# A change to a kernel

A Trainium2 kernel in Tile for eight cores. Each change is traced through the code before it is run; then its result is given, and at the end why.

## The inputs

From the reference program:

~~~python
kernel_name = 'mk_decoder_preln_d1_seqx_r8_d90bc3'
~~~

The reference program's inputs, by name, type and shape, before any split over the cores:

~~~text
x: bfloat16 [64, 64, 128]
ctx_1024: bfloat16 [64, 64, 128]
L0_attn_W_DQ: bfloat16 [128, 32]
L0_attn_b_DQ: bfloat16 [32]
L0_attn_W_UQ: bfloat16 [32, 1024]
L0_attn_b_UQ: bfloat16 [1024]
L0_attn_W_DKV: bfloat16 [128, 32]
L0_attn_b_DKV: bfloat16 [32]
L0_attn_W_UK: bfloat16 [32, 1024]
L0_attn_b_UK: bfloat16 [1024]
L0_attn_W_UV: bfloat16 [32, 1024]
L0_attn_b_UV: bfloat16 [1024]
L0_attn_W_QR: bfloat16 [32, 256]
L0_attn_b_QR: bfloat16 [256]
L0_attn_W_KR: bfloat16 [128, 32]
L0_attn_b_KR: bfloat16 [32]
L0_attn_W_O: bfloat16 [1024, 128]
L0_attn_b_O: bfloat16 [128]
L0_xattn_Wg: bfloat16 [128, 8]
L0_xattn_bg: bfloat16 [8]
L0_xattn_W1: bfloat16 [8, 128, 512]
L0_xattn_b1: bfloat16 [8, 512]
L0_xattn_W2: bfloat16 [8, 512, 128]
L0_xattn_b2: bfloat16 [8, 128]
L0_ffn_gate_w: bfloat16 [32, 128]
L0_ffn_gate_bias: bfloat16 [32]
L0_ffn_w_gate: bfloat16 [32, 64, 128]
L0_ffn_w_up: bfloat16 [32, 64, 128]
L0_ffn_w_down: bfloat16 [32, 128, 64]
L0_ffn_sh_gate: bfloat16 [128, 128]
L0_ffn_sh_up: bfloat16 [128, 128]
L0_ffn_sh_down: bfloat16 [128, 128]
~~~

## The kernel

This version passes the check below.

~~~python
import math
from concourse import bass, mybir
from concourse.libnrt import PhysicalAddress, logical_to_physical_core_id, get_dma_mask_from_physical
BF = mybir.dt.bfloat16
HF = mybir.dt.float16
F32 = mybir.dt.float32
ALU = mybir.AluOpType
ACTF = mybir.ActivationFunctionType
AX = mybir.AxisListType
ET = mybir.EngineType
ROWS = (("core_a", "core_b", "hbm"), None, None)
NG = 2
TG = 512 // NG
JT = TG // 128
NB = TG // 64
NBP = NB // 2
PB = 64 // JT
def input_shard_spec():
    return {"x": ROWS, "ctx_1024": ROWS}
def bc(ap, dim, n):
    shape = list(ap.shape)
    shape[dim] = n
    return ap.broadcast_to(shape)
def kernel(tc, ins, outs):
    nc = tc.nc
    A = lambda n: ins["L0_attn_" + n]
    X = lambda n: ins["L0_xattn_" + n]
    F = lambda n: ins["L0_ffn_" + n]
    out = outs[0]
    xv = ins["x"][:].flatten_outer_dims().rearrange("(g p j) d -> g p j d", g=NG, p=128)
    cv = ins["ctx_1024"][:].flatten_outer_dims().rearrange("(g p j) d -> g p j d", g=NG, p=128)
    of = out[:].flatten_outer_dims().rearrange("(r g p j) d -> r g p j d", r=8, g=NG, p=128)
    sync, act, dve, pool, pe = nc.sync, nc.scalar, nc.vector, nc.gpsimd, nc.tensor
    with (
        tc.sbuf_pool(name="const", bufs=1) as cst,
        tc.sbuf_pool(name="work", bufs=2) as wk,
        tc.psum_pool(name="psum", bufs=6) as psp,
        tc.psum_pool(name="accp", bufs=2) as accp,
    ):
        idf = cst.tile([128, 128], F32, name="idf")
        idb = cst.tile([128, 128], BF, name="idb")
        idh = cst.tile([128, 128], HF, name="idh")
        pool.memset(idf[:], 0.0)
        pool.affine_select(out=idf[:], in_=idf[:], compare_op=ALU.not_equal, fill=1.0, base=0,
                           pattern=[[-1, 128]], channel_multiplier=1)
        dve.tensor_copy(idh[:], idf[:])
        dve.tensor_copy(idb[:], idf[:])
        ones = cst.tile([1, 512], BF, name="ones")
        dve.memset(ones[:], 1.0)
        kz = [cst.tile([128, 2, TG], HF, name=f"kz{g}") for g in range(NG)]
        cq = [cst.tile([33, TG], HF, name=f"cq{g}") for g in range(NG)]
        ckz = [cst.tile([128, NBP, 2, 32], HF, name=f"ckz{g}") for g in range(NG)]
        for g in range(NG):
            dve.memset(kz[g][64:128, 0, :], 0.0)
            dve.memset(kz[g][0:64, 1, :], 0.0)
            dve.memset(ckz[g][64:128, :, 0, :], 0.0)
            dve.memset(ckz[g][0:64, :, 1, :], 0.0)
            dve.memset(cq[g][32:33, :], 1.0)
        bones = cst.tile([128, 2, 32], BF, name="bones")
        dve.memset(bones[:], 0.0)
        dve.memset(bones[0:64, 0, :], 1.0)
        dve.memset(bones[64:128, 1, :], 1.0)
        x_sb = [cst.tile([128, JT, 128], BF, name=f"x{g}") for g in range(NG)]
        c_sb = [cst.tile([128, JT, 128], BF, name=f"c{g}") for g in range(NG)]
        for g in range(NG):
            sync.dma_start(out=x_sb[g][:], in_=xv[g])
        wcat = cst.tile([128, 4, 32], BF, name="wcat")
        wdq = cst.tile([128, 32], BF, name="wdq")
        act.dma_start(out=wcat[:, 0, :], in_=A("W_DKV")[:, :])
        act.dma_start(out=wcat[:, 1, :], in_=A("W_KR")[:, :])
        act.dma_start(out=wdq[:], in_=A("W_DQ")[:, :])
        act.preload_act_table_set("natural_log_exp_and_others")
        stack = cst.tile([98, 1024], BF, name="stack")
        sync.dma_start(out=stack[0:32, :], in_=A("W_UQ")[:, :])
        sync.dma_start(out=stack[33:65, :], in_=A("W_UK")[:, :])
        sync.dma_start(out=stack[65:97, :], in_=A("W_UV")[:, :])
        rowb = cst.tile([1, 160], BF, name="rowb")
        pool.dma_start(out=rowb[:, 0:32], in_=A("b_DKV")[:].unsqueeze(0))
        pool.dma_start(out=rowb[:, 32:64], in_=A("b_KR")[:].unsqueeze(0))
        pool.dma_start(out=rowb[:, 128:160], in_=A("b_DQ")[:].unsqueeze(0))
        pool.tensor_copy(wcat[:, 2:4, :], wcat[:, 0:2, :])
        pool.tensor_copy(rowb[:, 64:128], rowb[:, 0:64])
        sync.dma_start(out=stack[32:33, :], in_=A("b_UQ")[:].unsqueeze(0))
        sync.dma_start(out=stack[97:98, :], in_=A("b_UV")[:].unsqueeze(0))
        qr = cst.tile([33, 8, 32], BF, name="qr")
        sync.dma_start(out=qr[0:32], in_=A("W_QR")[:, :].rearrange("c (h r) -> c h r", h=8))
        sync.dma_start(out=qr[32:33], in_=A("b_QR")[:].rearrange("(o h r) -> o h r", o=1, h=8))
        for g in range(NG):
            sync.dma_start(out=c_sb[g][:], in_=cv[g])
        wg = cst.tile([128, 8], BF, name="wg")
        sync.dma_start(out=wg[:], in_=X("Wg")[:, :])
        bg = cst.tile([128, 8], BF, name="bg")
        sync.dma_start(out=bg[:], in_=bc(X("bg")[:].unsqueeze(0), 0, 128))
        wo = cst.tile([128, 8, 128], BF, name="wo")
        sync.dma_start(out=wo[:], in_=A("W_O")[:, :].rearrange("(h d) o -> d h o", h=8))
        bo = cst.tile([128, 128], BF, name="bo")
        sync.dma_start(out=bo[:], in_=bc(A("b_O")[:].unsqueeze(0), 0, 128))
        w1 = cst.tile([128, 8, 512], BF, name="w1")
        for q in range(2):
            sync.dma_start(out=w1[:, 4 * q:4 * q + 4, :], in_=X("W1")[4 * q:4 * q + 4].rearrange("e d f -> d e f"))
        b1 = cst.tile([128, 32], BF, name="b1")
        sync.dma_start(out=b1[:], in_=X("b1")[:, :].rearrange("e f -> (e f)").rearrange("(p k) -> p k", k=32))
        b2 = cst.tile([128, 128], BF, name="b2")
        sync.dma_start(out=b2[:], in_=bc(X("b2")[:, :].unsqueeze(1), 1, 16))
        w2 = cst.tile([128, 32, 128], BF, name="w2")
        w2v = X("W2")[:].rearrange("e f d -> (e f) d").rearrange("(p k) d -> p k d", k=32)
        for q in range(2):
            sync.dma_start(out=w2[:, 16 * q:16 * q + 16, :], in_=w2v[:, 16 * q:16 * q + 16, :])
        wgn = cst.tile([128, 17, 128], BF, name="wgn")
        wun = cst.tile([128, 17, 128], BF, name="wun")
        wdn = cst.tile([128, 17, 128], BF, name="wdn")
        gwn = cst.tile([32, 128], BF, name="gwn")
        sync.dma_start(out=gwn[:], in_=F("gate_w")[:, :])
        gb = cst.tile([128, 32], BF, name="gb")
        sync.dma_start(out=gb[:], in_=bc(F("gate_bias")[:].unsqueeze(0), 0, 128))
        for t, n, s in ((wgn, "w_gate", "sh_gate"), (wun, "w_up", "sh_up")):
            sync.dma_start(out=t[:, 0:16, :], in_=F(n)[:].rearrange("e i h -> (e i) h").rearrange("(p k) h -> p k h", k=16))
            sync.dma_start(out=t[:, 16, :], in_=F(s)[:, :])
        sync.dma_start(
            out=wdn[:, 0:16, :].rearrange("p k h -> p (k h)").rearrange("p (e i) -> p e i", e=32),
            in_=F("w_down")[:].rearrange("e h i -> h e i"))
        sync.dma_start(out=wdn[:, 16, :], in_=F("sh_down")[:, :])
        b1f = cst.tile([128, 32], F32, name="b1f")
        pool.tensor_copy(b1f[:], b1[:])
        b2s = cst.tile([128, 128], HF, name="b2s")
        pool.tensor_scalar(b2s[:], b2[:], 1.0 / 16.0, None, ALU.mult)
        def bank(dt=F32, n=512):
            return psp.tile([128, n], dt, name="ps")
        th = cst.tile([128, 8, 98], BF, name="th")
        gm = cst.tile([33, 8, 64], HF, name="gm")
        uvo = cst.tile([128, 2, 128], HF, name="uvo")
        y0 = cst.tile([128, 128], F32, name="y0")
        def fold():
            pt = bank(BF, 1024)
            ptv = pt[:, 0:784].rearrange("p (h c) -> p h c", h=8)
            for h in range(8):
                pe.transpose(ptv[:, h, :], stack[:, 128 * h:128 * h + 128], idb[0:98, 0:98])
            act.copy(th[:], ptv)
            pa = bank()
            for h in range(8):
                pe.matmul(pa[0:33, 32 * h:32 * h + 32], lhsT=th[:, h, 0:33], rhs=th[:, h, 33:65], start=True, stop=True)
            dve.tensor_copy(gm[:, :, 0:32], pa[0:33, 0:256].rearrange("p (h c) -> p h c", h=8))
            pool.tensor_copy(gm[:, :, 32:64], qr[:])
            pu = bank()
            for hh in range(2):
                for hp in range(4):
                    h = 2 * hp + hh
                    pe.matmul(pu[32 * hp:32 * hp + 32, 128 * hh:128 * hh + 128], lhsT=th[:, h, 65:97], rhs=wo[:, h, :],
                              start=True, stop=True, tile_position=(0, 32 * hp))
            act.copy(uvo[:], pu[:, 0:256].rearrange("p (a o) -> p a o", a=2))
            py = bank()
            for h in range(8):
                pe.matmul(py[:, 0:128], lhsT=bc(th[:, h, 97:98], 1, 128), rhs=wo[:, h, :], start=(h == 0), stop=(h == 7))
            dve.tensor_tensor(y0[:], py[:, 0:128], bo[:], ALU.add)
        def layernorm_T(g, src, name, batch_major):
            st = wk.tile([128, JT, 6], F32, name="st")
            mv = wk.tile([128, JT, 2], F32, name="mv")
            rs = wk.tile([128, JT], F32, name="rs")
            xh = wk.tile([128, JT, 128], HF, name="xh")
            for j in range(JT):
                dve.bn_stats(st[:, j, :], src[:, j, :])
            for j in range(JT):
                dve.bn_aggr(mv[:, j, :], st[:, j, :])
            act.activation(rs[:], mv[:, :, 1], ACTF.Ln, bias=1e-5)
            act.activation(rs[:], rs[:], ACTF.Exp, scale=-0.5)
            for j in range(JT):
                dve.tensor_scalar(xh[:, j, :], src[:, j, :], mv[:, j, 0:1], rs[:, j:j + 1], ALU.subtract, ALU.mult)
            pt = bank(HF, 1024)
            for j in range(JT):
                pe.transpose(pt[:, 128 * j:128 * j + 128], xh[:, j, :], idh[:])
            xT = wk.tile([128, TG], HF, name=name)
            if batch_major:
                act.copy(xT[:].rearrange("q (b j p) -> q j b p", b=NB, j=JT),
                         pt[:, 0:TG].rearrange("q (j b p) -> q j b p", j=JT, b=NB))
            else:
                act.copy(xT[:], pt[:, 0:TG])
            return xT
        c1 = [cst.tile([128, TG], HF, name=f"c1_{g}") for g in range(NG)]
        def ctx_gate(g):
            pt = bank(BF, 1024)
            for j in range(JT):
                pe.transpose(pt[:, 128 * j:128 * j + 128], c_sb[g][:, j, :], idb[:])
            cT = wk.tile([128, TG], BF, name="cT")
            dve.tensor_copy(cT[:], pt[:, 0:TG])
            pl = bank()
            for j in range(JT):
                pe.matmul(pl[:, 8 * j:8 * j + 8], lhsT=cT[:, 128 * j:128 * j + 128], rhs=wg[:], start=True, stop=True)
            lg = wk.tile([128, JT, 8], F32, name="lg")
            dve.tensor_tensor(lg[:], pl[:, 0:8 * JT].rearrange("p (j e) -> p j e", j=JT),
                              bc(bg[:].unsqueeze(1), 1, JT), ALU.add)
            m8 = wk.tile([128, JT, 8], F32, name="m8")
            for j in range(JT):
                dve.max(m8[:, j, :], lg[:, j, :])
            d = wk.tile([128, JT, 8], F32, name="gd")
            dve.tensor_tensor(d[:], lg[:], bc(m8[:, :, 0:1], 2, 8), ALU.subtract)
            act.activation(d[:], d[:], ACTF.Exp)
            sel = wk.tile([128, JT, 8], F32, name="gsel")
            dve.tensor_tensor(sel[:], lg[:], bc(m8[:, :, 1:2], 2, 8), ALU.is_ge)
            dve.tensor_tensor(d[:], d[:], sel[:], ALU.mult)
            sm = wk.tile([128, JT], F32, name="gsm")
            dve.tensor_reduce(sm[:], d[:], axis=AX.X, op=ALU.add)
            dve.reciprocal(sm[:], sm[:])
            dve.tensor_tensor(d[:], d[:], bc(sm[:].unsqueeze(2), 2, 8), ALU.mult)
            cw = wk.tile([128, JT * 8, 16], HF, name="cw")
            dve.tensor_copy(cw[:], bc(d[:].rearrange("p j e -> p (j e)").unsqueeze(2), 2, 16))
            pc = bank()
            for j in range(JT):
                pe.matmul(pc[:, 128 * j:128 * j + 128], lhsT=cw[:, 8 * j:8 * j + 8, :].rearrange("p e r -> p (e r)"), rhs=idh[:],
                          start=True, stop=True)
            act.copy(c1[g][:], pc[:, 0:TG])
        HPB = 512 // TG
        SC = 1.0 / math.sqrt(160.0)
        x1 = [cst.tile([128, JT, 128], F32, name=f"x1_{g}") for g in range(NG)]
        xpy = [cst.tile([128, JT, 128], F32, name=f"xpy{g}") for g in range(NG)]
        def attention(g, xT):
            pool.tensor_tensor(xpy[g][:], x_sb[g][:], bc(y0[:].unsqueeze(1), 1, JT), ALU.add)
            pk = bank()
            pe.matmul(pk[:, 0:TG], lhsT=wcat[:], rhs=xT[:], start=True, stop=False)
            pe.matmul(pk[:, 0:TG], lhsT=rowb[:, 0:128], rhs=ones[:, 0:TG], start=False, stop=True)
            pq = bank()
            pe.matmul(pq[0:32, 0:TG], lhsT=wdq[:], rhs=xT[:], start=True, stop=False)
            pe.matmul(pq[0:32, 0:TG], lhsT=rowb[:, 128:160], rhs=ones[:, 0:TG], start=False, stop=True)
            act.copy(cq[g][0:32, :], pq[0:32, 0:TG])
            dve.tensor_copy(kz[g][0:64, 0, :], pk[0:64, 0:TG])
            act.copy(kz[g][64:128, 1, :], pk[64:128, 0:TG])
            pn = bank()
            for bp in range(NBP):
                pe.matmul(pn[:, 32 * bp:32 * bp + 32], lhsT=xT[:, 128 * bp:128 * bp + 128], rhs=wcat[:, 0, :],
                          start=True, stop=False)
                pe.matmul(pn[:, 32 * bp:32 * bp + 32], lhsT=ones[:, 0:128], rhs=rowb[:, 0:32],
                          start=False, stop=True)
            pnv = pn[:, 0:32 * NBP].rearrange("p (b c) -> p b c", b=NBP)
            for b2 in range(2):
                r = slice(64 * b2, 64 * b2 + 64)
                dve.tensor_copy(ckz[g][r, :, b2, :], pnv[r])
            q = wk.tile([128, 4, TG], HF, name="q")
            for i in range(4 // HPB):
                ps = bank()
                for u in range(HPB):
                    hp = i * HPB + u
                    pe.matmul(ps[:, TG * u:TG * u + TG], lhsT=gm[:, 2 * hp:2 * hp + 2, :], rhs=cq[g][:], start=True, stop=True)
                o = q[:, i * HPB:(i + 1) * HPB, :]
                (act.copy if i % 2 else dve.tensor_copy)(o, ps[:].rearrange("p (u t) -> p u t", u=HPB))
            mx = wk.tile([128, NB, 4], BF, name="mx")
            for bp in range(NBP):
                ps = bank()
                psv = ps[:].rearrange("p (b h t) -> p b h t", b=2, h=4)
                for b2 in range(2):
                    b = 2 * bp + b2
                    for hp in range(4):
                        for hh in range(2):
                            pe.matmul(psv[64 * hh:64 * hh + 64, b2, hp, :], lhsT=q[:, hp, 64 * b:64 * b + 64],
                                      rhs=kz[g][:, hh, 64 * b:64 * b + 64], start=True, stop=True,
                                      tile_position=(0, 64 * hh))
                dve.tensor_reduce(mx[:, 2 * bp:2 * bp + 2, :], psv, axis=AX.X, op=ALU.max, negate=True)
            e = wk.tile([128, NBP, 4, 2, 64], BF, name="e")
            for bp in range(NBP):
                ps = bank()
                psv = ps[:].rearrange("p (h a s) -> p h a s", h=4, a=2)
                for b2 in range(2):
                    b = 2 * bp + b2
                    for hh in range(2):
                        pe.matmul(psv[64 * b2:64 * b2 + 64, :, hh, :], lhsT=kz[g][:, hh, 64 * b:64 * b + 64],
                                  rhs=q[:, :, 64 * b:64 * b + 64], start=(hh == 0), stop=False,
                                  tile_position=(0, 64 * b2), skip_group_check=True)
                for b2 in range(2):
                    for hp in range(4):
                        pe.matmul(ps[64 * b2:64 * b2 + 64, 128 * hp:128 * hp + 128],
                                  lhsT=bc(mx[:, 2 * bp + b2, hp:hp + 1], 1, 64), rhs=idb[:],
                                  start=False, stop=(hp == 3), tile_position=(0, 64 * b2), skip_group_check=True)
                act.activation(e[:, bp], psv, ACTF.Exp, scale=SC)
            zn = wk.tile([128, 2 * JT, NB, PB], HF, name="zn")
            for q4 in range(NB // 4):
                pz = bank()
                pzv = pz[:].rearrange("p (b a s) -> p b a s", b=4, a=2)
                for bb in range(4):
                    b = 4 * q4 + bb
                    for hp in range(4):
                        pe.matmul(pzv[32 * hp:32 * hp + 32, bb], lhsT=ckz[g][:, b // 2, b % 2, :],
                                  rhs=e[:, b // 2, hp], start=True, stop=True, tile_position=(0, 32 * hp))
                pr = bank()
                prv = pr[:].rearrange("p (b a s) -> p b a s", b=4, a=2)
                for bb in range(4):
                    b = 4 * q4 + bb
                    for hp in range(4):
                        pe.matmul(prv[32 * hp:32 * hp + 32, bb], lhsT=bones[:, b % 2, :],
                                  rhs=e[:, b // 2, hp], start=True, stop=True, tile_position=(0, 32 * hp))
                rb = wk.tile([128, 512], F32, name="rb")
                act.activation(rb[:], pr[:], ACTF.Ln)
                act.activation(rb[:], rb[:], ACTF.Exp, scale=-1.0)
                dve.tensor_tensor(zn[:, :, 4 * q4:4 * q4 + 4, :].rearrange("p c b t -> p b c t"),
                                  pz[:].rearrange("p (b c t) -> p b c t", b=4, c=2 * JT),
                                  rb[:].rearrange("p (b c t) -> p b c t", b=4, c=2 * JT), ALU.mult)
            pyy = bank()
            for j in range(JT):
                for hh in range(2):
                    pe.matmul(pyy[:, 128 * j:128 * j + 128], lhsT=zn[:, hh * JT + j].rearrange("p b t -> p (b t)"), rhs=uvo[:, hh, :],
                              start=(hh == 0), stop=(hh == 1))
            dve.tensor_tensor(x1[g][:], pyy[:, 0:TG].rearrange("p (j d) -> p j d", j=JT), xpy[g][:], ALU.add)
        x2 = [cst.tile([128, JT, 128], F32, name=f"x2_{g}") for g in range(NG)]
        w1v = w1[:].rearrange("d e (q k) -> d e q k", k=32)
        def moe1(g):
            xT = layernorm_T(g, x1[g], "xT2", False)
            acc = accp.tile([128, 512], F32, name="acc")
            for j in range(JT):
                pe.matmul(acc[:, 128 * j:128 * j + 128], lhsT=c1[g][:, 128 * j:128 * j + 128], rhs=b2s[:],
                          start=(j == 0), stop=False, skip_group_check=True)
            for k0 in range(0, 32, 2):
                ps = bank()
                hr = wk.tile([128, 2, TG], HF, name="hr", bufs=4)
                for u in range(2):
                    k = k0 + u
                    o = ps[:, TG * u:TG * u + TG]
                    pe.matmul(o, lhsT=w1v[:, :, :, k], rhs=xT[:], start=True, stop=True)
                    if k % 8 in (3, 6):
                        dve.tensor_scalar(hr[:, u, :], o, b1f[:, k:k + 1], 0.0, ALU.add, ALU.max)
                    else:
                        act.activation(hr[:, u, :], o, ACTF.Relu, bias=b1f[:, k:k + 1])
                hc = wk.tile([128, 2, TG], HF, name="hc", bufs=4)
                (pool if k0 % 8 == 4 else dve).tensor_tensor(hc[:], hr[:], bc(c1[g][:].unsqueeze(1), 1, 2), ALU.mult)
                for u in range(2):
                    k = k0 + u
                    for j in range(JT):
                        pe.matmul(acc[:, 128 * j:128 * j + 128], lhsT=hc[:, u, 128 * j:128 * j + 128], rhs=w2[:, k, :],
                                  start=False, stop=(k == 31), skip_group_check=True)
            dve.tensor_tensor(x2[g][:], acc[:, 0:TG].rearrange("p (j d) -> p j d", j=JT), x1[g][:], ALU.add)
        wgT = cst.tile([128, 17, 128], BF, name="wgT")
        wuT = cst.tile([128, 17, 128], BF, name="wuT")
        wdT = cst.tile([128, 17, 128], BF, name="wdT")
        gwT = cst.tile([128, 32], BF, name="gwT")
        def ffn_weights():
            pt = bank(BF, 1024)
            pe.transpose(pt[:, 0:32], gwn[:], idb[0:32, 0:32])
            dve.tensor_copy(gwT[:], pt[:, 0:32])
            for n, (src, dst) in enumerate(((wgn, wgT), (wun, wuT), (wdn, wdT))):
                for k0 in (0, 8, 16):
                    ks = range(k0, min(k0 + 8, 17))
                    pt = bank(BF, 1024)
                    for k in ks:
                        if n == 2 and k < 16:
                            i = src[:, 0:16, :].rearrange("p k h -> p (k h)").rearrange("p (c k) -> p c k", k=16)[:, :, k]
                        else:
                            i = src[:, k, :]
                        pe.transpose(pt[:, 128 * (k - k0):128 * (k - k0) + 128], i, idb[:])
                    m = len(ks)
                    (act.copy if n % 2 else dve.tensor_copy)(
                        dst[:, k0:k0 + m, :].rearrange("p k h -> p (k h)"), pt[:, 0:128 * m])
        ob = [cst.tile([128, JT, 128], BF, name=f"ob{g}") for g in range(NG)]
        xT3 = {}
        c2 = {}
        def router(g):
            xT = layernorm_T(g, x2[g], "xT3", False)
            pl = bank()
            for j in range(JT):
                pe.matmul(pl[:, 32 * j:32 * j + 32], lhsT=xT[:, 128 * j:128 * j + 128], rhs=gwT[:], start=True, stop=True)
            s = wk.tile([128, JT, 32], F32, name="rs_s")
            act.activation(s[:], pl[:, 0:32 * JT].rearrange("p (j e) -> p j e", j=JT), ACTF.Exp, scale=-1.0)
            dve.tensor_scalar(s[:], s[:], 1.0, None, ALU.add)
            dve.reciprocal(s[:], s[:])
            sb = wk.tile([128, JT, 32], F32, name="rs_b")
            dve.tensor_tensor(sb[:], s[:], bc(gb[:].unsqueeze(1), 1, JT), ALU.add)
            pr = sb[:].rearrange("p j (h two) -> p (j h) two", two=2)
            m = wk.tile([128, JT * 16], F32, name="rs_m")
            s2 = wk.tile([128, JT * 16], F32, name="rs_s2")
            dve.tensor_tensor(m[:], pr[:, :, 0], pr[:, :, 1], ALU.max)
            dve.tensor_tensor(s2[:], pr[:, :, 0], pr[:, :, 1], ALU.add)
            mv_ = m[:].rearrange("p (g two) -> p g two", two=2)
            sv_ = s2[:].rearrange("p (g two) -> p g two", two=2)
            g1 = wk.tile([128, JT, 8], F32, name="rs_g1")
            g2 = wk.tile([128, JT, 8], F32, name="rs_g2")
            fl = lambda t: t[:].rearrange("p j e -> p (j e)")
            dve.tensor_tensor(fl(g1), mv_[:, :, 0], mv_[:, :, 1], ALU.add)
            dve.tensor_tensor(fl(g2), sv_[:, :, 0], sv_[:, :, 1], ALU.max)
            dve.tensor_tensor(g1[:], g1[:], g2[:], ALU.max)
            m8 = wk.tile([128, JT, 8], F32, name="rs_m8")
            for j in range(JT):
                dve.max(m8[:, j, :], g1[:, j, :])
            gk = wk.tile([128, JT, 8], F32, name="rs_gk")
            dve.tensor_tensor(gk[:], g1[:], bc(m8[:, :, 3:4], 2, 8), ALU.is_ge)
            mk = wk.tile([128, JT, 32], F32, name="rs_mk")
            dve.tensor_tensor(mk[:].rearrange("p j (g f) -> p (j g) f", f=4), sb[:].rearrange("p j (g f) -> p (j g) f", f=4),
                              bc(fl(gk).unsqueeze(2), 2, 4), ALU.mult)
            t8 = wk.tile([128, JT, 8], F32, name="rs_t8")
            mr = wk.tile([128, JT, 32], F32, name="rs_mr")
            for j in range(JT):
                dve.max(t8[:, j, :], mk[:, j, :])
                dve.match_replace(mr[:, j, :], t8[:, j, :], mk[:, j, :], -1e30)
            w = wk.tile([128, JT, 32], F32, name="rs_w")
            dve.scalar_tensor_tensor(w[:], mr[:], -1e29, s[:], ALU.is_lt, ALU.mult)
            sm = wk.tile([128, JT], F32, name="rs_sm")
            dve.tensor_reduce(sm[:], w[:], axis=AX.X, op=ALU.add)
            dve.tensor_scalar(sm[:], sm[:], 1e-20, 0.4, ALU.add, ALU.mult)
            dve.reciprocal(sm[:], sm[:])
            dve.tensor_tensor(w[:], w[:], bc(sm[:].unsqueeze(2), 2, 32), ALU.mult)
            cw = wk.tile([128, JT * 32, 4], BF, name="rs_cw")
            dve.tensor_copy(cw[:], bc(w[:].rearrange("p j e -> p (j e)").unsqueeze(2), 2, 4))
            pc = bank()
            for j in range(JT):
                pe.matmul(pc[:, 128 * j:128 * j + 128], lhsT=cw[:, 32 * j:32 * j + 32, :].rearrange("p e r -> p (e r)"), rhs=idb[:],
                          start=True, stop=True)
            c2[g] = cst.tile([128, TG], BF, name=f"c2_{g}")
            dve.tensor_copy(c2[g][:], pc[:, 0:TG])
            xT3[g] = xT
        def moe2(g):
            xT = xT3[g]
            acc = accp.tile([128, 512], F32, name="acc")
            groups = [(16,)] + [(k, k + 1) for k in range(0, 16, 2)]
            for n, ks in enumerate(groups):
                m = len(ks) * TG
                pg = bank()
                pu = bank()
                for t, wT in ((pg, wgT), (pu, wuT)):
                    for u, k in enumerate(ks):
                        pe.matmul(t[:, TG * u:TG * u + TG], lhsT=wT[:, k, :], rhs=xT[:], start=True, stop=True)
                sg = wk.tile([128, 2 * TG], BF, name="sg", bufs=4)
                act.activation(sg[:, 0:m], pg[:, 0:m], ACTF.Silu)
                hu = wk.tile([128, 2 * TG], BF, name="hu", bufs=4)
                dve.tensor_tensor(hu[:, 0:m], pu[:, 0:m], sg[:, 0:m], ALU.mult)
                if n > 0:
                    hd = wk.tile([128, 2 * TG], BF, name="hd", bufs=4)
                    (pool if n % 2 else dve).tensor_tensor(
                        hd[:].rearrange("p (u t) -> p u t", u=2), hu[:].rearrange("p (u t) -> p u t", u=2),
                        bc(c2[g][:].unsqueeze(1), 1, 2), ALU.mult)
                else:
                    hd = hu
                for u, k in enumerate(ks):
                    for j in range(JT):
                        pe.matmul(acc[:, 128 * j:128 * j + 128], lhsT=hd[:, TG * u + 128 * j:TG * u + 128 * j + 128],
                                  rhs=wdT[:, k, :], start=(n == 0 and j == 0), stop=(n == 8), skip_group_check=True)
            dve.tensor_tensor(ob[g][:], acc[:, 0:TG].rearrange("p (j d) -> p j d", j=JT), x2[g][:], ALU.add)
        every = cst.tile([128, 8, NG, JT, 128], BF, name="every")
        with tc.collective(replica_groups=[list(range(8))], shared_outs=[every[:]], sems=NG) as cc:
            xT1 = [layernorm_T(g, x_sb[g], f"xT1_{g}", True) for g in range(NG)]
            fold()
            for g in range(NG):
                attention(g, xT1[g])
            for g in range(NG):
                ctx_gate(g)
            ffn_weights()
            for g in range(NG):
                moe1(g)
                router(g)
            for g in range(NG):
                moe2(g)
            for arm in tc.SwitchCoreId([ET.Pool, ET.SP], n=128):
                rank = arm.logical % 8
                phys = lambda r: logical_to_physical_core_id(arm.logical - rank + r, arm.node_id_4)
                root = phys(0)
                if rank == 0:
                    inc = sum(bin(get_dma_mask_from_physical(phys(r), root)).count("1") for r in range(1, 8))
                    for g in range(NG):
                        sync.dma_start(out=of[0, g], in_=ob[g][:])
                    cc.wait_entry_barrier(synchronizes=[every[:]])
                    for g in range(NG):
                        cc.wait_inc(cc.sems[g], inc, acquire=[every[:, :, g]])
                        sync.dma_start(out=of[1:8, g].rearrange("r p j d -> p r j d"), in_=every[:, 1:8, g])
                else:
                    pa = PhysicalAddress.from_phys(root, node_id=arm.node_id_4)
                    for g in range(NG):
                        cc.remote_dma(every[:, rank, g], ob[g][:], remote_sem=cc.sems[g], pid=pa.pnc, routing_id=pa.rid,
                                      dma_engine_mask=get_dma_mask_from_physical(arm.pa.phys, root))
~~~

## The check

Each version is built for the chip and then run in the instruction-level simulator with its race detector on. The run must end, and the outputs must be finite and agree with the reference within bounds. A version can fail by a data race, a semaphore race, a deadlock, NaN or inf, wrong values, a read of memory that it has not written, or a refusal by the build. The simulator fills memory that was never written with NaN and refuses most reads of bytes that still belong to an earlier tile. Tile gives a tile its slot at its first write; tiles of one tag take their slots in the order in which the code first writes them, while other ready work may be reordered; a deadlock over slots is found when the kernel is built. The race detector takes semaphore waits and drains, with what follows from them, as order. Queue order serves between TensorE's matmuls and transposes, except in the row-tile case below; on another engine it does not order a compute instruction's write after an earlier compute instruction's read, whatever the distance. It also counts as data races, when nothing orders them, two engines on one PSUM bank and 32-partition quadrant, reads included; two matmuls from different row tiles of one tiling mode into one bank and quadrant; and two Pool instructions in which different Q7 cores both read or both write the same 16 partitions, the cores being counted from each operand's start partition. A wait on an engine's compute instruction covers its earlier compute instructions. Most reads of SBUF or PSUM bytes last written under another tensor's name are refused, padding included.

## Change 1, to the kernel above

~~~diff
--- before.py
+++ after.py
@@ -37,15 +37,13 @@
         tc.psum_pool(name="psum", bufs=6) as psp,
         tc.psum_pool(name="accp", bufs=2) as accp,
     ):
-        idf = cst.tile([128, 128], F32, name="idf")
         idb = cst.tile([128, 128], BF, name="idb")
         idh = cst.tile([128, 128], HF, name="idh")
-        pool.memset(idf[:], 0.0)
-        pool.affine_select(out=idf[:], in_=idf[:], compare_op=ALU.not_equal, fill=1.0, base=0,
-                           pattern=[[-1, 128]], channel_multiplier=1)
-        dve.tensor_copy(idh[:], idf[:])
-        dve.tensor_copy(idb[:], idf[:])
-        ones = cst.tile([1, 512], BF, name="ones")
+        for t in (idh, idb):
+            dve.memset(t[:], 0.0)
+            pool.affine_select(out=t[:], in_=t[:], compare_op=ALU.not_equal, fill=1.0, base=0,
+                               pattern=[[-1, 128]], channel_multiplier=1)
+        ones = cst.tile([1, 256], BF, name="ones")
         dve.memset(ones[:], 1.0)
         kz = [cst.tile([128, 2, TG], HF, name=f"kz{g}") for g in range(NG)]
         cq = [cst.tile([33, TG], HF, name=f"cq{g}") for g in range(NG)]
@@ -86,15 +84,21 @@
         sync.dma_start(out=qr[0:32], in_=A("W_QR")[:, :].rearrange("c (h r) -> c h r", h=8))
         sync.dma_start(out=qr[32:33], in_=A("b_QR")[:].rearrange("(o h r) -> o h r", o=1, h=8))
         for g in range(NG):
-            sync.dma_start(out=c_sb[g][:], in_=cv[g])
+            act.dma_start(out=c_sb[g][:], in_=cv[g])
         wg = cst.tile([128, 8], BF, name="wg")
-        sync.dma_start(out=wg[:], in_=X("Wg")[:, :])
+        act.dma_start(out=wg[:], in_=X("Wg")[:, :])
         bg = cst.tile([128, 8], BF, name="bg")
-        sync.dma_start(out=bg[:], in_=bc(X("bg")[:].unsqueeze(0), 0, 128))
+        pool.dma_start(out=bg[:], in_=bc(X("bg")[:].unsqueeze(0), 0, 128))
         wo = cst.tile([128, 8, 128], BF, name="wo")
         sync.dma_start(out=wo[:], in_=A("W_O")[:, :].rearrange("(h d) o -> d h o", h=8))
         bo = cst.tile([128, 128], BF, name="bo")
         sync.dma_start(out=bo[:], in_=bc(A("b_O")[:].unsqueeze(0), 0, 128))
+        wgn = cst.tile([128, 17, 128], BF, name="wgn")
+        wun = cst.tile([128, 17, 128], BF, name="wun")
+        wdn = cst.tile([128, 17, 128], BF, name="wdn")
+        for t, n, s in ((wgn, "w_gate", "sh_gate"), (wun, "w_up", "sh_up")):
+            sync.dma_start(out=t[:, 0:16, :], in_=F(n)[:].rearrange("e i h -> (e i) h").rearrange("(p k) h -> p k h", k=16))
+            sync.dma_start(out=t[:, 16, :], in_=F(s)[:, :])
         w1 = cst.tile([128, 8, 512], BF, name="w1")
         for q in range(2):
             sync.dma_start(out=w1[:, 4 * q:4 * q + 4, :], in_=X("W1")[4 * q:4 * q + 4].rearrange("e d f -> d e f"))
@@ -106,16 +110,10 @@
         w2v = X("W2")[:].rearrange("e f d -> (e f) d").rearrange("(p k) d -> p k d", k=32)
         for q in range(2):
             sync.dma_start(out=w2[:, 16 * q:16 * q + 16, :], in_=w2v[:, 16 * q:16 * q + 16, :])
-        wgn = cst.tile([128, 17, 128], BF, name="wgn")
-        wun = cst.tile([128, 17, 128], BF, name="wun")
-        wdn = cst.tile([128, 17, 128], BF, name="wdn")
         gwn = cst.tile([32, 128], BF, name="gwn")
         sync.dma_start(out=gwn[:], in_=F("gate_w")[:, :])
         gb = cst.tile([128, 32], BF, name="gb")
         sync.dma_start(out=gb[:], in_=bc(F("gate_bias")[:].unsqueeze(0), 0, 128))
-        for t, n, s in ((wgn, "w_gate", "sh_gate"), (wun, "w_up", "sh_up")):
-            sync.dma_start(out=t[:, 0:16, :], in_=F(n)[:].rearrange("e i h -> (e i) h").rearrange("(p k) h -> p k h", k=16))
-            sync.dma_start(out=t[:, 16, :], in_=F(s)[:, :])
         sync.dma_start(
             out=wdn[:, 0:16, :].rearrange("p k h -> p (k h)").rearrange("p (e i) -> p e i", e=32),
             in_=F("w_down")[:].rearrange("e h i -> h e i"))
@@ -141,6 +139,7 @@
                 pe.matmul(pa[0:33, 32 * h:32 * h + 32], lhsT=th[:, h, 0:33], rhs=th[:, h, 33:65], start=True, stop=True)
             dve.tensor_copy(gm[:, :, 0:32], pa[0:33, 0:256].rearrange("p (h c) -> p h c", h=8))
             pool.tensor_copy(gm[:, :, 32:64], qr[:])
+        def fold2():
             pu = bank()
             for hh in range(2):
                 for hp in range(4):
@@ -152,7 +151,8 @@
             for h in range(8):
                 pe.matmul(py[:, 0:128], lhsT=bc(th[:, h, 97:98], 1, 128), rhs=wo[:, h, :], start=(h == 0), stop=(h == 7))
             dve.tensor_tensor(y0[:], py[:, 0:128], bo[:], ALU.add)
-        def layernorm_T(g, src, name, batch_major):
+        xT1, xT2, xT3 = ([cst.tile([128, TG], HF, name=f"xT{i}_{g}") for g in range(NG)] for i in (1, 2, 3))
+        def layernorm_T(g, src, dst, batch_major=False, on_pool=False):
             st = wk.tile([128, JT, 6], F32, name="st")
             mv = wk.tile([128, JT, 2], F32, name="mv")
             rs = wk.tile([128, JT], F32, name="rs")
@@ -161,20 +161,25 @@
                 dve.bn_stats(st[:, j, :], src[:, j, :])
             for j in range(JT):
                 dve.bn_aggr(mv[:, j, :], st[:, j, :])
-            act.activation(rs[:], mv[:, :, 1], ACTF.Ln, bias=1e-5)
-            act.activation(rs[:], rs[:], ACTF.Exp, scale=-0.5)
+            if on_pool:
+                pool.tensor_scalar(rs[:], mv[:, :, 1], 1e-5, -0.5, ALU.add, ALU.pow)
+            else:
+                act.activation(rs[:], mv[:, :, 1], ACTF.Ln, bias=1e-5)
+                act.activation(rs[:], rs[:], ACTF.Exp, scale=-0.5)
+            yield
             for j in range(JT):
                 dve.tensor_scalar(xh[:, j, :], src[:, j, :], mv[:, j, 0:1], rs[:, j:j + 1], ALU.subtract, ALU.mult)
             pt = bank(HF, 1024)
             for j in range(JT):
                 pe.transpose(pt[:, 128 * j:128 * j + 128], xh[:, j, :], idh[:])
-            xT = wk.tile([128, TG], HF, name=name)
+            yield
+            xT = dst[g]
             if batch_major:
                 act.copy(xT[:].rearrange("q (b j p) -> q j b p", b=NB, j=JT),
                          pt[:, 0:TG].rearrange("q (j b p) -> q j b p", j=JT, b=NB))
             else:
                 act.copy(xT[:], pt[:, 0:TG])
-            return xT
+            yield
         c1 = [cst.tile([128, TG], HF, name=f"c1_{g}") for g in range(NG)]
         def ctx_gate(g):
             pt = bank(BF, 1024)
@@ -182,6 +187,7 @@
                 pe.transpose(pt[:, 128 * j:128 * j + 128], c_sb[g][:, j, :], idb[:])
             cT = wk.tile([128, TG], BF, name="cT")
             dve.tensor_copy(cT[:], pt[:, 0:TG])
+            yield
             pl = bank()
             for j in range(JT):
                 pe.matmul(pl[:, 8 * j:8 * j + 8], lhsT=cT[:, 128 * j:128 * j + 128], rhs=wg[:], start=True, stop=True)
@@ -201,6 +207,7 @@
             dve.tensor_reduce(sm[:], d[:], axis=AX.X, op=ALU.add)
             dve.reciprocal(sm[:], sm[:])
             dve.tensor_tensor(d[:], d[:], bc(sm[:].unsqueeze(2), 2, 8), ALU.mult)
+            yield
             cw = wk.tile([128, JT * 8, 16], HF, name="cw")
             dve.tensor_copy(cw[:], bc(d[:].rearrange("p j e -> p (j e)").unsqueeze(2), 2, 16))
             pc = bank()
@@ -208,12 +215,13 @@
                 pe.matmul(pc[:, 128 * j:128 * j + 128], lhsT=cw[:, 8 * j:8 * j + 8, :].rearrange("p e r -> p (e r)"), rhs=idh[:],
                           start=True, stop=True)
             act.copy(c1[g][:], pc[:, 0:TG])
+            yield
         HPB = 512 // TG
         SC = 1.0 / math.sqrt(160.0)
         x1 = [cst.tile([128, JT, 128], F32, name=f"x1_{g}") for g in range(NG)]
         xpy = [cst.tile([128, JT, 128], F32, name=f"xpy{g}") for g in range(NG)]
-        def attention(g, xT):
-            pool.tensor_tensor(xpy[g][:], x_sb[g][:], bc(y0[:].unsqueeze(1), 1, JT), ALU.add)
+        def attention(g):
+            xT = xT1[g]
             pk = bank()
             pe.matmul(pk[:, 0:TG], lhsT=wcat[:], rhs=xT[:], start=True, stop=False)
             pe.matmul(pk[:, 0:TG], lhsT=rowb[:, 0:128], rhs=ones[:, 0:TG], start=False, stop=True)
@@ -233,6 +241,7 @@
             for b2 in range(2):
                 r = slice(64 * b2, 64 * b2 + 64)
                 dve.tensor_copy(ckz[g][r, :, b2, :], pnv[r])
+            yield
             q = wk.tile([128, 4, TG], HF, name="q")
             for i in range(4 // HPB):
                 ps = bank()
@@ -241,6 +250,7 @@
                     pe.matmul(ps[:, TG * u:TG * u + TG], lhsT=gm[:, 2 * hp:2 * hp + 2, :], rhs=cq[g][:], start=True, stop=True)
                 o = q[:, i * HPB:(i + 1) * HPB, :]
                 (act.copy if i % 2 else dve.tensor_copy)(o, ps[:].rearrange("p (u t) -> p u t", u=HPB))
+            yield
             mx = wk.tile([128, NB, 4], BF, name="mx")
             for bp in range(NBP):
                 ps = bank()
@@ -253,6 +263,7 @@
                                       rhs=kz[g][:, hh, 64 * b:64 * b + 64], start=True, stop=True,
                                       tile_position=(0, 64 * hh))
                 dve.tensor_reduce(mx[:, 2 * bp:2 * bp + 2, :], psv, axis=AX.X, op=ALU.max, negate=True)
+                yield
             e = wk.tile([128, NBP, 4, 2, 64], BF, name="e")
             for bp in range(NBP):
                 ps = bank()
@@ -269,6 +280,7 @@
                                   lhsT=bc(mx[:, 2 * bp + b2, hp:hp + 1], 1, 64), rhs=idb[:],
                                   start=False, stop=(hp == 3), tile_position=(0, 64 * b2), skip_group_check=True)
                 act.activation(e[:, bp], psv, ACTF.Exp, scale=SC)
+                yield
             zn = wk.tile([128, 2 * JT, NB, PB], HF, name="zn")
             for q4 in range(NB // 4):
                 pz = bank()
@@ -291,16 +303,19 @@
                 dve.tensor_tensor(zn[:, :, 4 * q4:4 * q4 + 4, :].rearrange("p c b t -> p b c t"),
                                   pz[:].rearrange("p (b c t) -> p b c t", b=4, c=2 * JT),
                                   rb[:].rearrange("p (b c t) -> p b c t", b=4, c=2 * JT), ALU.mult)
+            yield
+            pool.tensor_tensor(xpy[g][:], x_sb[g][:], bc(y0[:].unsqueeze(1), 1, JT), ALU.add)
             pyy = bank()
             for j in range(JT):
                 for hh in range(2):
                     pe.matmul(pyy[:, 128 * j:128 * j + 128], lhsT=zn[:, hh * JT + j].rearrange("p b t -> p (b t)"), rhs=uvo[:, hh, :],
                               start=(hh == 0), stop=(hh == 1))
             dve.tensor_tensor(x1[g][:], pyy[:, 0:TG].rearrange("p (j d) -> p j d", j=JT), xpy[g][:], ALU.add)
+            yield
         x2 = [cst.tile([128, JT, 128], F32, name=f"x2_{g}") for g in range(NG)]
         w1v = w1[:].rearrange("d e (q k) -> d e q k", k=32)
         def moe1(g):
-            xT = layernorm_T(g, x1[g], "xT2", False)
+            xT = xT2[g]
             acc = accp.tile([128, 512], F32, name="acc")
             for j in range(JT):
                 pe.matmul(acc[:, 128 * j:128 * j + 128], lhsT=c1[g][:, 128 * j:128 * j + 128], rhs=b2s[:],
@@ -309,9 +324,10 @@
                 ps = bank()
                 hr = wk.tile([128, 2, TG], HF, name="hr", bufs=4)
                 for u in range(2):
+                    pe.matmul(ps[:, TG * u:TG * u + TG], lhsT=w1v[:, :, :, k0 + u], rhs=xT[:], start=True, stop=True)
+                for u in range(2):
                     k = k0 + u
                     o = ps[:, TG * u:TG * u + TG]
-                    pe.matmul(o, lhsT=w1v[:, :, :, k], rhs=xT[:], start=True, stop=True)
                     if k % 8 in (3, 6):
                         dve.tensor_scalar(hr[:, u, :], o, b1f[:, k:k + 1], 0.0, ALU.add, ALU.max)
                     else:
@@ -323,7 +339,9 @@
                     for j in range(JT):
                         pe.matmul(acc[:, 128 * j:128 * j + 128], lhsT=hc[:, u, 128 * j:128 * j + 128], rhs=w2[:, k, :],
                                   start=False, stop=(k == 31), skip_group_check=True)
+                yield
             dve.tensor_tensor(x2[g][:], acc[:, 0:TG].rearrange("p (j d) -> p j d", j=JT), x1[g][:], ALU.add)
+            yield
         wgT = cst.tile([128, 17, 128], BF, name="wgT")
         wuT = cst.tile([128, 17, 128], BF, name="wuT")
         wdT = cst.tile([128, 17, 128], BF, name="wdT")
@@ -332,7 +350,11 @@
             pt = bank(BF, 1024)
             pe.transpose(pt[:, 0:32], gwn[:], idb[0:32, 0:32])
             dve.tensor_copy(gwT[:], pt[:, 0:32])
+            yield
+        def ffn_weights2(which):
             for n, (src, dst) in enumerate(((wgn, wgT), (wun, wuT), (wdn, wdT))):
+                if n not in which:
+                    continue
                 for k0 in (0, 8, 16):
                     ks = range(k0, min(k0 + 8, 17))
                     pt = bank(BF, 1024)
@@ -345,18 +367,18 @@
                     m = len(ks)
                     (act.copy if n % 2 else dve.tensor_copy)(
                         dst[:, k0:k0 + m, :].rearrange("p k h -> p (k h)"), pt[:, 0:128 * m])
+                    yield
         ob = [cst.tile([128, JT, 128], BF, name=f"ob{g}") for g in range(NG)]
-        xT3 = {}
         c2 = {}
         def router(g):
-            xT = layernorm_T(g, x2[g], "xT3", False)
+            xT = xT3[g]
             pl = bank()
             for j in range(JT):
                 pe.matmul(pl[:, 32 * j:32 * j + 32], lhsT=xT[:, 128 * j:128 * j + 128], rhs=gwT[:], start=True, stop=True)
             s = wk.tile([128, JT, 32], F32, name="rs_s")
-            act.activation(s[:], pl[:, 0:32 * JT].rearrange("p (j e) -> p j e", j=JT), ACTF.Exp, scale=-1.0)
-            dve.tensor_scalar(s[:], s[:], 1.0, None, ALU.add)
-            dve.reciprocal(s[:], s[:])
+            act.activation(s[:], pl[:, 0:32 * JT].rearrange("p (j e) -> p j e", j=JT), ACTF.Tanh, scale=0.5)
+            dve.tensor_scalar(s[:], s[:], 0.5, 0.5, ALU.mult, ALU.add)
+            yield
             sb = wk.tile([128, JT, 32], F32, name="rs_b")
             dve.tensor_tensor(sb[:], s[:], bc(gb[:].unsqueeze(1), 1, JT), ALU.add)
             pr = sb[:].rearrange("p j (h two) -> p (j h) two", two=2)
@@ -372,6 +394,7 @@
             dve.tensor_tensor(fl(g1), mv_[:, :, 0], mv_[:, :, 1], ALU.add)
             dve.tensor_tensor(fl(g2), sv_[:, :, 0], sv_[:, :, 1], ALU.max)
             dve.tensor_tensor(g1[:], g1[:], g2[:], ALU.max)
+            yield
             m8 = wk.tile([128, JT, 8], F32, name="rs_m8")
             for j in range(JT):
                 dve.max(m8[:, j, :], g1[:, j, :])
@@ -385,6 +408,7 @@
             for j in range(JT):
                 dve.max(t8[:, j, :], mk[:, j, :])
                 dve.match_replace(mr[:, j, :], t8[:, j, :], mk[:, j, :], -1e30)
+            yield
             w = wk.tile([128, JT, 32], F32, name="rs_w")
             dve.scalar_tensor_tensor(w[:], mr[:], -1e29, s[:], ALU.is_lt, ALU.mult)
             sm = wk.tile([128, JT], F32, name="rs_sm")
@@ -400,7 +424,7 @@
                           start=True, stop=True)
             c2[g] = cst.tile([128, TG], BF, name=f"c2_{g}")
             dve.tensor_copy(c2[g][:], pc[:, 0:TG])
-            xT3[g] = xT
+            yield
         def moe2(g):
             xT = xT3[g]
             acc = accp.tile([128, 512], F32, name="acc")
@@ -427,21 +451,33 @@
                     for j in range(JT):
                         pe.matmul(acc[:, 128 * j:128 * j + 128], lhsT=hd[:, TG * u + 128 * j:TG * u + 128 * j + 128],
                                   rhs=wdT[:, k, :], start=(n == 0 and j == 0), stop=(n == 8), skip_group_check=True)
+                yield
             dve.tensor_tensor(ob[g][:], acc[:, 0:TG].rearrange("p (j d) -> p j d", j=JT), x2[g][:], ALU.add)
+            yield
+        def weave(main, *sides):
+            sides = [(at, it) for at, it in sides]
+            for i, _ in enumerate(main):
+                for at, it in sides:
+                    if i >= at:
+                        next(it, None)
+            for _, it in sides:
+                for _ in it:
+                    pass
+        def chain(*its):
+            for it in its:
+                yield from it
         every = cst.tile([128, 8, NG, JT, 128], BF, name="every")
         with tc.collective(replica_groups=[list(range(8))], shared_outs=[every[:]], sems=NG) as cc:
-            xT1 = [layernorm_T(g, x_sb[g], f"xT1_{g}", True) for g in range(NG)]
+            weave(layernorm_T(0, x_sb[0], xT1, True), (1, layernorm_T(1, x_sb[1], xT1, True)))
             fold()
-            for g in range(NG):
-                attention(g, xT1[g])
-            for g in range(NG):
-                ctx_gate(g)
-            ffn_weights()
-            for g in range(NG):
-                moe1(g)
-                router(g)
-            for g in range(NG):
-                moe2(g)
+            weave(chain(attention(0), layernorm_T(0, x1[0], xT2)),
+                  (1, attention(1)), (2, chain(ctx_gate(0), ctx_gate(1))), (4, chain(iter([fold2()]))),
+                  (5, chain(ffn_weights(), ffn_weights2((0, 1)))))
+            weave(moe1(0), (0, layernorm_T(1, x1[1], xT2)), (4, ffn_weights2((2,))))
+            weave(moe1(1), (1, chain(layernorm_T(0, x2[0], xT3), router(0))))
+            weave(moe2(0), (1, chain(layernorm_T(1, x2[1], xT3, on_pool=True), router(1))))
+            for _ in moe2(1):
+                pass
             for arm in tc.SwitchCoreId([ET.Pool, ET.SP], n=128):
                 rank = arm.logical % 8
                 phys = lambda r: logical_to_physical_core_id(arm.logical - rank + r, arm.node_id_4)
~~~

### Trace

1. The hunks, in order.
 - Identities: `idf` goes; `idh`, `idb` are each memset by `dve` and filled in place by `pool.affine_select`. `ones` shrinks to [1, 256].
 - DMA: `c_sb`, `wg` go on `act`, `bg` on `pool`; `wgn`, `wun` loads and the `wdn` allocation move up.
 - `fold` splits off `fold2` (`pu`, `uvo`, `py`, `y0`).
 - `xT1..xT3` become six `cst` tiles; `layernorm_T` becomes a generator writing `dst[g]`, with a Pool `pow` branch.
 - `ctx_gate`, `attention`, `moe1`, `ffn_weights`, `ffn_weights2`, `router`, `moe2` become generators. `xpy` moves after `zn`.
 - `moe1` issues both matmuls before the two reads.
 - `router` takes Tanh in place of Exp plus reciprocal.
 - `weave` and `chain` drive the rest, apart from `fold()` and the last `moe2(1)`.

2. Identities. Does anything read them before both writes? `dve.memset(t[:], 0.0)` covers all 128x128, then the Pool select reads and writes the same tile at partition 0, so each Q7 core touches its own 16 partitions. The cross-engine dependency is a RAW and WAW on one tile name, which gets a semaphore. Values 0 and 1 are exact in both formats. SBUF is legal for Pool. Every transpose follows in code.

3. `ones` at 256 columns: uses are `ones[:, 0:TG]` with TG = 256 and `ones[:, 0:128]`. Both fit exactly.

4. DMAs. Sources and destinations keep their shapes and dtypes, so no cast and no transpose reaches the wrong queue. `bg` repeats a source row, which is only a read. Readers wait on each transfer through tile dependencies, so the issuing queue does not matter. `wdn` is allocated earlier but still written by the two later `w_down` and `sh_down` transfers. Covered.

5. Space. Added: six [128, 256] fp16 tiles, 3072 bytes per partition. Removed: the `wk` tags `xT1_0`, `xT1_1`, `xT2`, `xT3` at two slots of 512 bytes, 4096 bytes, plus `idf` and half of `ones`. The total falls.

6. `fold2()` inside `chain(iter([fold2()]))`: is it a generator that never runs? It has no `yield`, so Python runs it while the arguments of the second `weave` are built, before any step of `attention(0)`. The list holds None, and iterating it emits nothing. `th` was written by `fold()` just before; `uvo` and `y0` are thus written before every read, the moved `pool.tensor_tensor(xpy[g]...)` included. The code placement at 4 has no effect, but the order is right.

7. First weave. Main yields three times. i=0: nothing on the side (at=1). i=1: after the transposes of g=0, the side emits statistics of g=1. i=2: after the copy of `xT1[0]`, the side transposes; the drain then emits the copy of `xT1[1]`. Tags `st`, `mv`, `rs`, `xh` have two users in two slots.

8. Second weave with NB=4, NBP=2. Attention yields at 0 (`ckz`), 1 (`q`), 2 and 3 (`mx`), 4 and 5 (`e`), 6 (`zn`), 7 (`x1`); the chained layernorm yields at 8, 9, 10.
 - attention(1) starts at i=1 and writes `x1[1]` at i=8. `xT1[1]` was ready.
 - ctx gates run i=2..4 and i=5..7, one at a time; `d` and `cT` cross a yield but their tags see at most two live tiles.
 - The ffn chain has 1+6 steps from i=5; six run by i=10 and the drain completes the seventh.
 Is `x1[0]` read before written? The layernorm starts after i=7's resume, behind `x1[0]`. Closed by the `chain` order.

9. Could slots lock? A lock needs an old tile whose last access sits behind, and depends on, a later tile of the same tag. The only `ps` tile held over a yield is the layernorm `pt`. In the second weave, between its transposes at i=9 and copy at i=10 only a weight-transpose bank is taken; the copy depends on the transposes alone. The six banks serve, and `q`, `mx`, `e`, `zn` have exactly two users each for two slots. The third user of `st` waits on the first, long finished. `accp` holds `acc` of one phase with a free second slot. No cycle appears.

10. Third weave: `moe1(0)` needs `xT2[0]` and `c1[0]`, both emitted in the second weave. It yields 16 times plus one; the side writes `xT2[1]` by i=2, and `ffn_weights2((2,))` writes `wdT` at i=4,5,6 from three banks. Fourth: `moe1(1)` reads `xT2[1]`; from i=1 the side normalises `x2[0]`, written at the end of the third, then runs `router(0)`, which needs `gwT`, ready. Fifth: `moe2(0)` reads `xT3[0]`, `c2[0]`, `wgT`, `wuT`, `wdT`; the side takes `x2[1]` and `router(1)`. Last, `moe2(1)` reads `xT3[1]` and `c2[1]`, guaranteed by the drain loop in `weave`.

11. PSUM in `moe1`: two matmuls fill halves of one bank, then readers follow. At k0=2, k=2 goes to `act` and k=3 to `dve` on the same bank. Is that a collision? The dependency tracker orders any same-bank pair of two engines within a tensor, so they serialise. The second `start=True` clears written bits but not data, as the Trainium skill's PSUM page says; each half is a closed group, so nothing is lost. The woven phases use separate tiles, hence separate banks while those tiles are live together.

12. Pool `pow`: `rs = (var + 1e-5) ** -0.5`, SBUF operands, fp32, start partition 0. This matches exp(-0.5 ln). The Trainium skill does not say whether Pool takes this op; it is an operand with no line behind it. With var positive no NaN arises.

13. Router: `tanh(0.5 x) * 0.5 + 0.5` equals the sigmoid. The ScalarE page gives tanh a tighter ULP budget than exp. Very negative logits would lose relative precision by cancellation, but the scores are then compared and normalised over eight chosen experts, so ordinary logits lose little. `s` stays live across yields in its own slot.

14. Weighing. No fault was followed to a failure. The remaining doubts are small: build acceptance of the Pool `pow` and of the 16-bit `affine_select`, and routing flips from the tanh form. The riskiest new access is the late `xpy` read of `y0`, closed by the eager `fold2()` call. A pass is expected.

Verdict before the run: it passes the check (chance of passing: 86 in 100).

### Result

The version was refused by the build.

~~~text
AssertionError: tensor_scalar on nc.gpsimd: op0=add and op1=pow must each be one of bypass, add, subtract, mult, max, min, is_equal, is_gt, is_ge, is_le, is_lt, the Pool engine's TENSOR_SCALAR op set (neuron-cc: NCC_IXCG966 "Instruction engine check failed (Pool)"; a bit-vector op pair is a Vector-engine-only form there, NCC_IBIR766). not_equal and the bit-vector ops run on nc.vector.tensor_scalar; divide, pow, mod and abs_max on neither engine's tensor_scalar
~~~

## Trying a fix

The message refuses a tensor_scalar on nc.gpsimd with op0=add and op1=pow. The only such call is the new branch `pool.tensor_scalar(rs[:], mv[:, :, 1], 1e-5, -0.5, ALU.add, ALU.pow)`, traced when the fifth weave first advances `layernorm_T(1, x2[1], xT3, on_pool=True)`. `add` is in the listed Pool set and `pow` is not. Step 12 doubted this op but left its legality open. Moving the line to `dve` would not serve, since the message rules pow out on both engines. A repair has to supply (var + 1e-5) to the power -0.5 from accepted instructions. The Ln and Exp pair of the other branch does so and serves every other layernorm, so the switch goes. The other Pool tensor_scalar, for `b2s`, uses mult alone.

~~~diff
--- before.py
+++ after.py
@@ -153,5 +153,5 @@
             dve.tensor_tensor(y0[:], py[:, 0:128], bo[:], ALU.add)
         xT1, xT2, xT3 = ([cst.tile([128, TG], HF, name=f"xT{i}_{g}") for g in range(NG)] for i in (1, 2, 3))
-        def layernorm_T(g, src, dst, batch_major=False, on_pool=False):
+        def layernorm_T(g, src, dst, batch_major=False):
             st = wk.tile([128, JT, 6], F32, name="st")
             mv = wk.tile([128, JT, 2], F32, name="mv")
@@ -162,9 +162,6 @@
             for j in range(JT):
                 dve.bn_aggr(mv[:, j, :], st[:, j, :])
-            if on_pool:
-                pool.tensor_scalar(rs[:], mv[:, :, 1], 1e-5, -0.5, ALU.add, ALU.pow)
-            else:
-                act.activation(rs[:], mv[:, :, 1], ACTF.Ln, bias=1e-5)
-                act.activation(rs[:], rs[:], ACTF.Exp, scale=-0.5)
+            act.activation(rs[:], mv[:, :, 1], ACTF.Ln, bias=1e-5)
+            act.activation(rs[:], rs[:], ACTF.Exp, scale=-0.5)
             yield
             for j in range(JT):
@@ -476,5 +473,5 @@
             weave(moe1(0), (0, layernorm_T(1, x1[1], xT2)), (4, ffn_weights2((2,))))
             weave(moe1(1), (1, chain(layernorm_T(0, x2[0], xT3), router(0))))
-            weave(moe2(0), (1, chain(layernorm_T(1, x2[1], xT3, on_pool=True), router(1))))
+            weave(moe2(0), (1, chain(layernorm_T(1, x2[1], xT3), router(1))))
             for _ in moe2(1):
                 pass
~~~

No pow is left, and the last layernorm now takes the same two activations as the other five. The patch adds no tile and moves no yield, so slots and space stay as traced. The Ln and Exp now fall among the Silu calls of `moe2(0)`, which needs activation table switches but changes no value. What the early refusal may hide is a fault in the weaving or a routing flip from the Tanh form; both look unlikely, so a pass is expected. Chance of passing: 86 in 100.

The patched version passed the check.

The run confirms that the refused op pair was the only obstacle to passing; the patched version was not run on a chip. The patch cures the fault for the check. It gives up the change's Pool branch: the last layernorm takes its root on `act`, among the Silu calls of `moe2(0)`, and no run counted the table switches that the forecast expects. The woven order and the Tanh router stay, none of them tested alone.

## Why change 1 failed

The deciding rule comes from the message: on `nc.gpsimd`, each op of a `tensor_scalar` must belong to Pool's own op set for that instruction, and `pow` does not. Before the change every layernorm formed this root with `ACTF.Ln` and `ACTF.Exp` on `act`, and the one `tensor_scalar` on Pool used `ALU.mult`, so the rule was never touched.

On a chip. The build refuses this version, so no program exists and nothing reaches a chip.

The trace in hindsight. Step 12 went wrong. It singled out the `pow` operand and then closed on the value and the absence of NaN. Legality for that engine and instruction was left open, and step 14 counted it as a small doubt. The printed code gave a warning: the only other use of Pool's `tensor_scalar`, for `b2s`, is a plain mult, and the kernel before the change computes this same root with `ACTF.Ln` and `ACTF.Exp` on `act`. That suggests risk but does not state the op set, which the message prints.

Step 14's other doubts, the 16-bit `affine_select` and the routing after the Tanh form, came to nothing in the check: the patched version keeps both and passes. The counts of steps 5 and 8 hold, and step 6 is right that `fold2()` ran eagerly.

To carry over. When a change moves arithmetic to Pool's `tensor_scalar`, check each of op0 and op1 against that instruction's own op set: operands in SBUF and a correct formula do not make the op legal. `pow` is refused there and, by the same message, in a `tensor_scalar` on `nc.vector` too.
